# A change to a kernel

A Trainium2 kernel in raw Bass. Each change is traced through the code before it is run; then its result is given, and at the end why.

## The inputs

From the reference program:

~~~python
kernel_name = 'mk_seq_postln_d1_jaxref_r8_0adee2'
~~~

The reference program's inputs, by name, type and shape:

~~~text
L0_attn_x: float32 [4, 1024, 128]
L0_attn_Wq: float32 [128, 128]
L0_attn_Wk: float32 [128, 128]
L0_attn_Wv: float32 [128, 128]
L0_attn_Wo: float32 [128, 128]
L0_attn_Wg1: float32 [128, 8]
L0_attn_Wg2: float32 [8, 128]
L0_attn_ln_w: float32 [128]
L0_attn_ln_b: float32 [128]
L0_ffn_gate_w: float32 [128, 8]
L0_ffn_Wg: float32 [8, 128, 352]
L0_ffn_Wu: float32 [8, 128, 352]
L0_ffn_Wd: float32 [8, 352, 128]
L0_ffn_Sg: float32 [128, 176]
L0_ffn_Su: float32 [128, 176]
L0_ffn_Sd: float32 [176, 128]
~~~

## The kernel

This version passes the check below. Parts that the changes do not touch are left out, as marked.

~~~python
import math
from contextlib import ExitStack
import numpy as np
import concourse.bass as bass
from concourse import mybir
TOKENS, CH, HEADS, HD = 4096, 128, 16, 8
P = 128
H = P // 2
TILES = TOKENS // P
SEQ = 1024
BATCH_TILES = SEQ // P
EPS = 1e-5
U = 4
EXPERTS, TOP, INNER, SHARED = 8, 2, 352, 176
IC = 3
SC = 2
SLOTS = 2 * P
REGION = TOKENS + SLOTS
SLOT_TILES = (TOP * TOKENS + EXPERTS * (SLOTS - 1)) // SLOTS
DUMMY = SLOT_TILES - TOP * TOKENS // SLOTS
ROW = 132
DEST, WEIGHT = 128, 129
# ... lines 23 to 30 stand in the diff
YROWS = TOP * TOKENS + (EXPERTS + DUMMY) * SLOTS
# ... lines 32 to 46 left out
             "countdown": np.tile(EXPERTS - np.arange(EXPERTS)[None, :], (P, 1)),
# ... lines 48 to 59 left out
    rows = np.zeros(((EXPERTS + DUMMY) * SLOTS, ROW), np.int32)
# ... lines 61 to 66 left out
_, CONST_AT = constants()
CONST_W = sum(w for _, w in CONST_AT.values())
def build(nc, x, xT, Wqkv, Wg1T, Wg2, Wo, ln, gate_w, Wg, Wu, Wd, Sgu, Sd, consts, halves, indices, pads, out):
    f32, f16, i32, u32 = mybir.dt.float32, mybir.dt.float16, mybir.dt.int32, mybir.dt.uint32
    ALU, ACT, AX = mybir.AluOpType, mybir.ActivationFunctionType, mybir.AxisListType
    ctx = ExitStack()
    with ctx:
        sb = lambda n, s, d=f32: ctx.enter_context(nc.sbuf_tensor(n, s, d))
        ps = lambda n, s, d=f32: ctx.enter_context(nc.psum_tensor(n, s, d))
        sem = lambda n: ctx.enter_context(nc.semaphore(n))
        const_sb = sb("const_sb", [P, CONST_W])
        C = lambda k: const_sb[:, CONST_AT[k][0]:CONST_AT[k][0] + CONST_AT[k][1]]
        half = sb("half", [P, 2 * P + EXPERTS], f16)
        earlier_tokens, all_ones, first_places = half[:, 0:P], half[:, P:2 * P], half[:, 2 * P:]
# ... lines 81 to 93 left out
        router_w_hi = sb("router_w_hi", [P, EXPERTS], f16)
        router_w_lo = sb("router_w_lo", [P, EXPERTS], f16)
        silu_warm = sb("silu_warm", [P, 1])
        x_sb = sb("x_sb", [P, TILES, P])
        x1_rows = sb("x1_rows", [P, TILES, TOP, ROW])
        x1T = sb("x1T", [P, 2, TOKENS], f16)
# ... lines 100 to 105 left out
        v_spread = sb("v_spread", [P, VR, 2, 8, 32])
        masked_energies = sb("masked_energies", [P, 2, 4, 256])
# ... lines 108 to 110 left out
        gated_out = sb("gated_out", [P, 2, P])
        squares_out = sb("squares_out", [P, P])
        stat = sb("stat", [P, 2, 3])
        var_eps = sb("var_eps", [P, 2])
        rstd = sb("rstd", [P, 2, 2])
        x1_shift = sb("x1_shift", [P, 2])
        x_plus = sb("x_plus", [P, 2, P])
# ... lines 118 to 123 left out
        chosen = sb("chosen", [P, 2, R + 1, EXPERTS], f16)
# ... lines 125 to 137 left out
        real_tiles = sb("real_tiles", [P, U], i32)
# ... lines 139 to 145 stand in the diff
        w_down = sb("w_down", [P, EXPERTS, IC * P])
        w_hi_flat, w_lo_flat = (w[:, :, :, :].rearrange("p e g n -> p (e g n)") for w in (w_hi, w_lo))
# ... lines 148 to 156 stand in the diff
        silu_gate = arena[:, n:n + 2 * IC * SLOTS].rearrange("p (a c n) -> p a c n", a=2, c=IC)
        n += 2 * IC * SLOTS
        hidden_T = arena[:, n:n + 2 * IC * SLOTS].rearrange("p (a c n) -> p a c n", a=2, c=IC)
        n += 2 * IC * SLOTS
# ... lines 161 to 168 stand in the diff
        final_parts = sb("final_parts", [P, TILES, 6])
# ... lines 170 to 173 left out
        rows = nc.dram_tensor("rows", [(EXPERTS + 1) * REGION, ROW], f32).ap()
        ydram = nc.dram_tensor("ydram", [YROWS, P], f32).ap()
        b_in = ps("b_in", [P, 512])
        b_turn = ps("b_turn", [P, 512])
        b_es = ps("b_es", [P, 4, 512])
# ... lines 179 to 182 left out
        gate_ps = b_turn[:, 2 * P:3 * P]
# ... lines 184 to 193 stand in the diff
        sum_banks = [None] * SUMS_ON_DVE + [b_in[:, :], b_es[:, 3, :], b_turn[:, :], b_o[:, :], b_es[:, 0, :]]
        up_banks = [(b_es[:, 0, :], b_es[:, 1, :], b_es[:, 2, :]), (b_es[:, 3, :], b_turn[:, :], b_o[:, :])]
# ... lines 196 to 202 stand in the diff
        setup_dve = sem("setup_dve")
        setup_pool = sem("setup_pool")
        shared_w_padded = sem("shared_w_padded")
        weights_padded = sem("weights_padded")
# ... lines 207 to 210 left out
        v_done = sem("v_done")
# ... lines 212 to 218 left out
        products_masked = sem("products_masked")
        state_added = sem("state_added")
# ... lines 221 to 226 stand in the diff
        x_biased = sem("x_biased")
        x_summed = sem("x_summed")
# ... lines 229 to 231 left out
        x1_done = sem("x1_done")
        x1T_hi_done = sem("x1T_hi_done")
        x1T_lo_done = sem("x1T_lo_done")
        logits_read = sem("logits_read")
        marks_summed = sem("marks_summed")
        countdown_set = sem("countdown_set")
        route_step = sem("route_step")
        choice_marked = sem("choice_marked")
# ... lines 240 to 242 left out
        rank_read = sem("rank_read")
        placed = sem("placed")
        destinations_set = sem("destinations_set")
        table_step = sem("table_step")
        table_made = sem("table_made")
        table_loaded = sem("table_loaded")
        fill_rows_stored = sem("fill_rows_stored")
        dummy_rows_stored = sem("dummy_rows_stored")
        shared_gate_done = sem("shared_gate_done")
        shared_up_done = sem("shared_up_done")
        shared_silu_done = sem("shared_silu_done")
        shared_hidden_done = sem("shared_hidden_done")
        shared_y_done = sem("shared_y_done")
# ... lines 256 to 277 left out
        masked = [sem(f"masked{r}") for r in range(2)]
        slots_loaded = [sem(f"slots_loaded{k}") for k in range(U)]
        rows_scattered = [sem(f"rows_scattered{k}") for k in range(R)]
        yscaled = [sem(f"yscaled{k}") for k in range(U)]
# ... lines 282 to 301 stand in the diff
            for i in range(peel):
# ... lines 303 to 315 left out
        def _(sp):
# ... lines 317 to 323 left out
            for b in range(4):
                sp.dma_start(x_sb[:, 8 * b:8 * b + 8, :], x[SEQ * b:SEQ * (b + 1), :].rearrange("(t p) c -> p t c", p=P)).then_inc(x_loaded, 16)
            sp.dma_start(rows[EXPERTS * REGION:EXPERTS * REGION + DUMMY * SLOTS, :], pads[EXPERTS * SLOTS:, :]).then_inc(dummy_rows_stored, 16)
# ... lines 327 to 343 stand in the diff
                if t % 2 == 0:
                    load_ffn(t // 2 - XR // 2)
            sp.wait_ge(table_made, 1)
# ... lines 347 to 354 stand in the diff
            sp.wait_ge(fill_rows_stored, 16 * EXPERTS)
# ... lines 356 to 387 left out
        def _(pe):
# ... lines 389 to 410 left out
                nc.tensor.transpose(b_turn[:, 0:P], roped[:, t % KR, P:2 * P], C("identity"))
                nc.tensor.transpose(b_turn[:, P:2 * P], roped[:, t % KR, 0:P], C("identity")).then_inc(turned, 1)
# ... lines 413 to 434 left out
            def attend(t):
# ... lines 436 to 447 left out
                for j in range(2):
                    for c in range(2):
                        for g in range(4):
                            scores = masked_energies[:, t % 2, g, P * c + H * j:P * c + H * j + H]
# ... lines 452 to 457 stand in the diff
                    return
                if tile(s - 3):
                    pe.wait_ge(x_summed, s - 2)
# ... lines 461 to 464 left out
                if quad_ranked(s - 1) is not None:
                    pe.wait_ge(rank_read, quad_ranked(s - 1) + 1)
                last = None
# ... lines 468 to 496 stand in the diff
                if tile(s - 2):
# ... lines 498 to 519 stand in the diff
                    pe.wait_ge(gate_tanh_done, TILES); pe.wait_ge(turns_copied, TILES)
                if q == 1:
                    pe.wait_ge(gated, TILES)
                pe.wait_ge(shared_hidden_done, 2 * q + 2)
                if q >= 2:
# ... lines 525 to 532 stand in the diff
            nc.tensor.matmul(b_p[:, 0:P], C("center"), wo_scaled[:, :], start=True, stop=True)
# ... lines 534 to 539 left out
            for s in range(LAST_STEP + 1):
                bank_p(s)
                proj(s + 3)
                attend(s - 1)
# ... lines 544 to 557 stand in the diff
# ... lines 558 to 561 left out
                for b in range(2):
                    mm = nc.tensor.transpose(slots_T_ps[:, b * P:(b + 1) * P], slot_rows[:, k, b, 0:P], C("identity"))
# ... lines 564 to 613 left out
                nc.tensor.matmul(sum_banks[q], C("identity"), group(x_sb, q), start=True, stop=False, skip_group_check=True)
            for q in range(SUMS_ON_DVE, FINALS):
                pe.wait_ge(results_loaded[q], 32)
                nc.tensor.matmul(sum_banks[q], C("identity"), group(y0, q), start=False, stop=False, skip_group_check=True)
                nc.tensor.matmul(sum_banks[q], C("identity"), group(y1, q), start=False, stop=True, skip_group_check=True).then_inc(results_summed, 1)
        @block.scalar
        def _(act):
# ... lines 621 to 644 left out
            def turns_copy(t):
# ... lines 646 to 653 left out
                if tile(t - GR):
                    act.wait_ge(gated, t - GR + 1)
                nc.scalar.activation(gate_tanh[:, t % GR, :], gate_ps, ACT.Tanh, scale=0.5).then_inc(gate_tanh_done, 1)
# ... lines 657 to 663 stand in the diff
                if tile(t - 1):
# ... lines 665 to 671 stand in the diff
                act.wait_ge(x1_shift_done, t + 1)
                both = x_plus[:, t % 2, :].unsqueeze(1).broadcast_to([P, TOP, P])
                nc.scalar.activation(x1_rows[:, t, :, 0:P], both, ACT.Identity, scale=rstd[:, 1 - t % 2, 1:2], bias=x1_shift[:, t % 2:t % 2 + 1]).then_inc(x1_done, 1)
            def weigh(g):
                act.wait_ge(gap_done, g + 1)
                nc.scalar.activation(gap_tanh[:, :], gap[:, g % 2, :], ACT.Tanh, scale=0.5).then_inc(gap_tanh_done, 1)
                act.wait_ge(gap_tanh_done, g + 1)
                for c in range(TOP):
                    ins = nc.scalar.activation(x1_rows[:, R * g:R * g + R, c, WEIGHT:WEIGHT + 1], gap_tanh[:, :].unsqueeze(2), ACT.Copy,
                                               scale=(0.5, -0.5)[c], bias=0.5)
# ... lines 682 to 699 stand in the diff
            nc.scalar.activation(w_gate[:, :], b_p[:, P:2 * P], ACT.Copy).then_inc(setup_act, 1)
            nc.scalar.activation(rhs2[:, P:], b_p[:, 0:P], ACT.Copy, scale=math.sqrt(CH)).then_inc(setup_act, 1)
# ... lines 702 to 705 left out
            for s in range(LAST_STEP + 1):
# ... lines 707 to 713 left out
                normalise(s - 3)
# ... lines 715 to 726 stand in the diff
# ... lines 727 to 762 left out
        def _(dve):
# ... lines 764 to 783 left out
            def mask(t, r):
                if not tile(t):
                    return
                dve.wait_ge(products_done if r else energies_done, t + 1)
                if tile(t - 2):
                    dve.wait_ge(attended, t - 1)
                tri = C("tri").unsqueeze(1).unsqueeze(1).broadcast_to([P, 2, 4, H])
                nc.vector.tensor_tensor(masked_energies[:, t % 2, 2 * r:2 * r + 2, :].rearrange("p c (b n) -> p c b n", n=H),
                                        b_es[:, 2 * r:2 * r + 2, 0:256].rearrange("p c (b n) -> p c b n", n=H), tri, ALU.mult).then_inc(masked[r], 1)
            def mask_products(t):
                if not tile(t):
                    return
                dve.wait_ge(products_done, t + 1)
                if tile(t - 2):
                    dve.wait_ge(attended, t - 1); dve.wait_ge(state_added, t - 1 - (t - 1) // BATCH_TILES)
                nc.vector.tensor_tensor(products[:, t % 2, :, :], products_ps.rearrange("p (a n) -> p a n", a=2),
                                        C("own").unsqueeze(1).broadcast_to([P, 2, P]), ALU.mult).then_inc(products_masked, 1)
            def gate(t):
                if not tile(t):
                    return
                dve.wait_ge(attended, t + 1); dve.wait_ge(gate_tanh_done, t + 1)
                if tile(t - 2):
                    dve.wait_ge(bank_p_written, t - 1)
                nc.vector.scalar_tensor_tensor(out=gated_out[:, t % 2, :], in0=gate_tanh[:, t % GR, :], scalar=1.0, in1=outT,
                                               op0=ALU.add, op1=ALU.mult).then_inc(gated, 1)
            def add_x(t):
                if not tile(t):
                    return
                if t % R == 0:
                    dve.wait_ge(x_biased, t // R + 1)
# ... lines 814 to 820 stand in the diff
                    return
                dve.wait_ge(powers_done, t + 2); dve.wait_ge(x1_moments, t + 1)
                nc.vector.scalar_tensor_tensor(out=x1_shift[:, t % 2:t % 2 + 1], in0=stat[:, 1 - t % 2, 1:2], scalar=-1.0, in1=rstd[:, 1 - t % 2, 1:2],
                                               op0=ALU.mult, op1=ALU.mult).then_inc(x1_shift_done, 1)
            def x_stats(t):
                if not tile(t):
                    return
                dve.wait_ge(x_summed, t + 1)
                nc.vector.bn_stats(moment_parts[:, t % 2, :], x_plus[:, t % 2, :]).then_inc(x1_stats, 1)
            def x_moments(t):
                if not tile(t):
                    return
                dve.wait_ge(x1_stats, t + 1)
                nc.vector.bn_aggr(stat[:, 1 - t % 2, 1:3], moment_parts[:, t % 2, :]).then_inc(x1_moments, 1)
            def x1T_lo(t):
# ... lines 836 to 852 stand in the diff
                route(nc.vector.tensor_reduce(top_score[:, :], is_top[:, :, :], AX.X, ALU.max))
                route(nc.vector.tensor_tensor(one_hot[:, g % 2, 0, :, :], countdown, wide(top_score[:, :]), ALU.is_equal))
                nc.vector.scalar_tensor_tensor(out=rest_logits[:, :, :], in0=one_hot[:, g % 2, 0, :, :], scalar=FAR_BELOW, in1=logits,
# ... lines 856 to 861 stand in the diff
                route(nc.vector.tensor_reduce(top_score[:, :], is_top[:, :, :], AX.X, ALU.max))
                route(nc.vector.tensor_tensor(one_hot[:, g % 2, 1, :, :], countdown, wide(top_score[:, :]), ALU.is_equal))
            def mark(g):
# ... lines 865 to 868 left out
                if g < QUADS - 1:
                    dve.wait_ge(choice_marked, g + 1)
# ... lines 871 to 877 stand in the diff
                dve.wait_ge(rank_read, g + 1)
                with nc.allow_low_precision("whole numbers below 2^24, exact in either type"):
                    nc.vector.tensor_reduce(place[:, g, :, :], picked_places[:, :, :, :], AX.X, ALU.add).then_inc(placed, 1)
            def shared_add(q):
# ... lines 882 to 896 stand in the diff
                    nc.vector.tensor_tensor(shared_lo[:, :, 0:SHARED], shared_staged[:, :, :], shared_hi[:, :, 0:SHARED], ALU.subtract).then_inc(weights_lo_done, 1)
# ... lines 898 to 911 stand in the diff
                chain(nc.vector.tensor_copy(tile_sums[0][:, :], tiles_int[:, :]))
                for n in range(3):
                    d = 1 << n
# ... lines 915 to 920 stand in the diff
                chain(nc.vector.tensor_reduce(entry[:, 1:2], ended_tiles[:, :], AX.X, ALU.add))
# ... lines 922 to 927 left out
                chain(nc.vector.tensor_scalar(real_tiles[:, :], C("countdown")[:, EXPERTS - U:], tile_sums[3][:, EXPERTS - 1:], -1.0, ALU.add, ALU.add))
# ... lines 929 to 933 left out
            nc.vector.tensor_copy(countdown_ps, C("countdown")).then_inc(countdown_set, 1)
# ... lines 935 to 939 left out
            nc.vector.memset(w_lo_rows[:, :, INNER:], 0.0).then_inc(weights_padded, 1)
            nc.vector.memset(shared_hi[:, :, SHARED:], 0.0).then_inc(weights_padded, 1)
# ... lines 942 to 953 stand in the diff
                x_stats(s - 2)
# ... lines 955 to 964 left out
                x1T_lo(s - 4)
# ... lines 966 to 983 stand in the diff
# ... lines 984 to 1033 left out
            final_scale(FINALS - 1)
# ... lines 1035 to 1041 stand in the diff
            nc.gpsimd.memset(x1_rows[:, :, :, P:], 0.0).then_inc(setup_pool, 1)
# ... lines 1043 to 1078 left out
            def scatter(t, c):
                if t % R == 0 and c == 0:
                    pool.wait_ge(placed, t // R + 1); pool.wait_ge(weighed, t // R + 1); pool.wait_ge(destinations_set, 1)
                nc.gpsimd.indirect_dma_start(out=rows, out_offset=bass.IndirectOffsetOnAxis(ap=place[:, t // R, c, t % R:t % R + 1], axis=0),
                                             in_=x1_rows[:, t, c, :], in_offset=None).then_inc(rows_scattered[t % R], 16)
# ... lines 1084 to 1091 left out
            for s in range(LAST_STEP + 1):
# ... lines 1093 to 1100 left out
                if s < QUADS:
# ... lines 1102 to 1108 stand in the diff
                for b in range(2):
# ... lines 1110 to 1135 left out
        Sgu=_np.stack([f("Sg"), f("Su")], 1), Sd=f("Sd"),
# ... lines 1137 to 1147 left out
~~~

## The check

Each version is built for the chip and then run in the instruction-level simulator with its race detector on. The run must end, and the outputs must be finite and agree with the reference within bounds. A version can fail by a data race, a semaphore race, a deadlock, NaN or inf, wrong values, a read of memory that it has not written, or a refusal by the build. The simulator fills memory that was never written with NaN and refuses most reads of bytes that still belong to an earlier tile.

## Change 1, to the kernel above

~~~diff
--- before.py
+++ after.py
@@ -23,8 +23,7 @@
 R = 4
 QUADS = TILES // R
 XR, KR, TR, VR, GR, SR = 4, 4, 3, 5, 3, 3
-LAST_STEP = TILES + 5
-SPLIT_FROM = 10
+LAST_STEP = TILES
 FINALS, FT = 8, TILES // 8
 SUMS_ON_DVE = 3
 FINALS_ON_DVE = (5,)
@@ -139,7 +138,7 @@
         real_scatters = sb("real_scatters", [P, U], i32)
         tile_entries = sb("tile_entries", [P, 2], i32)
         tile_list = sb("tile_list", [1, 2 * P], i32)
-        FFN_LOADS = 16 * (3 + 2 + IC)
+        DOWN_LOADS = 16 * (3 + IC)
         ffn_staged = sb("ffn_staged", [P, EXPERTS, 2, INNER])
         w_hi = sb("w_hi", [P, EXPERTS, 2, IC * P], f16)
         w_lo = sb("w_lo", [P, EXPERTS, 2, IC * P], f16)
@@ -148,9 +147,9 @@
         w_hi_rows, w_lo_rows = (w[:, :, :, :].rearrange("p e g n -> p (e g) n") for w in (w_hi, w_lo))
         w_down_flat = w_down[:, :, :].rearrange("p e n -> p (e n)")
         shared_staged = sb("shared_staged", [P, 2, SHARED])
-        shared_hi = sb("shared_hi", [P, 2, SC * P], f16)
-        shared_lo = sb("shared_lo", [P, 2, SC * P], f16)
-        shared_w_down = sb("shared_w_down", [P, SC, P])
+        shared_hi = sb("shared_hi", [P, 2, P + H], f16)
+        shared_lo = sb("shared_lo", [P, 2, P + H], f16)
+        shared_w_down = sb("shared_w_down", [P, 1 + 2, P])
         arena = ffn_staged[:, :, :, :].rearrange("p e g n -> p (e g n)")
         slot_rows = arena[:, 0:U * 2 * ROW].rearrange("p (a b n) -> p a b n", a=U, b=2)
         n = U * 2 * ROW
@@ -161,8 +160,9 @@
         scaled_y = arena[:, n:n + U * 2 * P].rearrange("p (a b n) -> p a b n", a=U, b=2)
         slots_T = sb("slots_T", [P, 2, 2, SLOTS], f16)
         slot_meta = sb("slot_meta", [P, U, 2, 2])
-        shared_hidden_T = masked_energies[:, :, :, :].rearrange("p a b n -> p a (b n)").rearrange("p a (c n) -> p a c n", c=SC)
-        shared_silu_T = v_spread[:, 0:4, :, :, :].rearrange("p a c i n -> p (a c i n)").rearrange("p (a c n) -> p a c n", a=2, c=SC)
+        shared_hidden = masked_energies[:, :, :, :].rearrange("p a b n -> p a (b n)")
+        shared_silu = v_spread[:, 0:4, :, :, :].rearrange("p a c i n -> p (a c i n)").rearrange("p (a n) -> p a n", a=2)
+        first_rows, last_rows = slice(0, 512), slice(512, 768)
         x1_flat = x1_rows[:, :, :, :].rearrange("p t c n -> p (t c n)")
         y0 = x1_flat[:, 0:TILES * P].rearrange("p (t c) -> p t c", c=P)
         y1 = x1_flat[:, TILES * P:2 * TILES * P].rearrange("p (t c) -> p t c", c=P)
@@ -184,10 +184,14 @@
         projected_out = b_p[:, 0:2 * P]
         x1T_ps = b_p[:, 2 * P:3 * P]
         logits_ps = b_p[:, 3 * P:3 * P + R * EXPERTS]
+        last_projected_out = b_in[:, 0:2 * P]
+        last_logits_ps = b_in[:, 2 * P:2 * P + R * EXPERTS]
+        last_x1T_ps = b_es[:, 3, 0:P]
         rank_ps = b_p[:, 3 * P + R * EXPERTS:3 * P + 2 * R * EXPERTS]
         ends_ps = b_p[:, 3 * P + 2 * R * EXPERTS:3 * P + (2 * R + 1) * EXPERTS]
         countdown_ps = b_p[:, 3 * P + (2 * R + 1) * EXPERTS:3 * P + (2 * R + 2) * EXPERTS]
-        shared_up_banks = [b_es[:, n, :] for n in range(4)]
+        shared_gate_ps = [b_es[:, 0, :], b_es[:, 2, 0:256]]
+        shared_up_ps = [b_es[:, 1, :], b_es[:, 2, 256:512]]
         shared_y = [b_turn[:, :], b_o[:, :]]
         slots_T_ps = b_in[:, 0:SLOTS]
         y_ps = b_p[:, 0:SLOTS]
@@ -196,7 +200,8 @@
         weights_loaded = sem("weights_loaded")
         x_loaded = sem("x_loaded")
         indices_loaded = sem("indices_loaded")
-        ffn_loaded = sem("ffn_loaded")
+        up_loaded = sem("up_loaded")
+        down_loaded = sem("down_loaded")
         warm_zeroed = sem("warm_zeroed")
         setup_act = sem("setup_act")
         setup_products = sem("setup_products")
@@ -221,6 +226,10 @@
         attended = sem("attended")
         gated = sem("gated")
         bank_p_written = sem("bank_p_written")
+        last_projected = sem("last_projected")
+        last_turned = sem("last_turned")
+        last_logits = sem("last_logits")
+        last_ranked = sem("last_ranked")
         squares_summed = sem("squares_summed")
         var_eps_done = sem("var_eps_done")
         powers_done = sem("powers_done")
@@ -282,20 +291,19 @@
         y_scattered = [sem(f"y_scattered{k}") for k in range(U)]
         results_loaded = [sem(f"results_loaded{k}") for k in range(FINALS)]
         block = ctx.enter_context(nc.Block())
-        up_at = {TILES: 0, TILES + 1: 1, TILES + 3: 2, TILES + 5: 3}
-        down_at = {TILES + 2: 0, TILES + 4: 1}
-        UPS_IN_STEPS, DOWNS_IN_STEPS = len(up_at), len(down_at)
+        high_halves_at = {3 + n: n - 1 for n in range(5)} | {10 + 4 * n: 4 + n for n in range(4)}
+        low_halves_at = {4 + n: n - 1 for n in range(5)}
         def tile(t):
             return 0 <= t < TILES
         def quad_routed(s):
             t = s - 5
             return t // R if tile(t) and t % R == R - 1 else None
         def rank_step(g):
-            return R * g + R - 1 + 5 + (2 if g < QUADS - 1 else 1)
+            return R * g + R - 1 + 5 + 2
         def quad_ranked(s):
             return next((g for g in range(QUADS) if rank_step(g) == s), None)
         def quad_second(s):
-            return quad_routed(s - 1) if quad_routed(s - 1) != QUADS - 1 and quad_routed(s) != QUADS - 1 else quad_routed(s)
+            return quad_routed(s - 1)
         def summed(q, n):
             return x_sb[:, FT * q + n, :] if q < SUMS_ON_DVE else sum_banks[q][:, n * P:(n + 1) * P]
         def slot_steps(eng, body, n, after, peel):
@@ -327,17 +335,18 @@
             w_down_chunks = w_down[:, :, :].rearrange("p e (c h) -> p e c h", c=IC)
             def load_ffn(part):
                 if part == 0:
-                    sp.dma_start(shared_staged[:, :, :], Sgu).then_inc(ffn_loaded, 16)
-                    sp.dma_start(ffn_staged[:, :, 0, :], Wg.rearrange("e h i -> h e i")).then_inc(ffn_loaded, 16)
+                    sp.dma_start(shared_staged[:, :, :], Sgu).then_inc(up_loaded, 16)
+                    sp.dma_start(ffn_staged[:, :, 0, :], Wg.rearrange("e h i -> h e i")).then_inc(up_loaded, 16)
+                    sp.dma_start(ffn_staged[:, :, 1, :], Wu.rearrange("e h i -> h e i")).then_inc(up_loaded, 16)
                 if part == 1:
-                    sp.dma_start(ffn_staged[:, :, 1, :], Wu.rearrange("e h i -> h e i")).then_inc(ffn_loaded, 16)
-                    sp.dma_start(shared_w_down[:, 0, :], Sd[0:P, :]).then_inc(ffn_loaded, 16)
+                    sp.dma_start(shared_w_down[:, 0, :], Sd[0:P, :]).then_inc(down_loaded, 16)
                     sp.wait_ge(shared_w_padded, 1)
-                    sp.dma_start(shared_w_down[0:SHARED - P, 1, :], Sd[P:SHARED, :]).then_inc(ffn_loaded, 16)
+                    for h in range(2):
+                        sp.dma_start(shared_w_down[H * h:H * h + SHARED - P, 1 + h, :], Sd[P:SHARED, :]).then_inc(down_loaded, 16)
                 if part == 2:
                     for c in range(IC):
                         n = min(P, INNER - c * P)
-                        sp.dma_start(w_down_chunks[0:n, :, c, :], Wd[:, c * P:c * P + n, :].rearrange("e i h -> i e h")).then_inc(ffn_loaded, 16)
+                        sp.dma_start(w_down_chunks[0:n, :, c, :], Wd[:, c * P:c * P + n, :].rearrange("e i h -> i e h")).then_inc(down_loaded, 16)
             for t in range(XR, TILES):
                 sp.wait_ge(turned, t - XR + 1)
                 sp.dma_start(xT_ring[:, t % XR, :], xT[:, t * P:(t + 1) * P]).then_inc(xT_loaded[t % XR], 16)
@@ -347,8 +356,9 @@
             for e in range(EXPERTS):
                 end = sp.value_load(ends[0:1, e:e + 1], min_val=0, max_val=EXPERTS * REGION)
                 sp.dma_start(rows[bass.ds(end, SLOTS), :], pads[e * SLOTS:(e + 1) * SLOTS, :]).then_inc(fill_rows_stored, 16)
-            sp.wait_ge(table_made, 2)
-            sp.dma_start(tile_list[0:1, :], tile_entries[:, :]).then_inc(table_loaded, 16)
+                if e == EXPERTS // 2 - 1:
+                    sp.wait_ge(table_made, 2)
+                    sp.dma_start(tile_list[0:1, :], tile_entries[:, :]).then_inc(table_loaded, 16)
             sp.wait_ge(table_loaded, 16)
             for k in range(R):
                 sp.wait_ge(rows_scattered[k], 32 * QUADS)
@@ -452,6 +462,29 @@
                             mm = nc.tensor.matmul(outT[32 * g:32 * g + 32, H * c:H * c + H], v_spread[:, t % VR, c, 2 * g + j, :], scores,
                                                   start=False, stop=(j == 1), tile_position=(0, 32 * g), skip_group_check=True)
                 mm.then_inc(attended, 1)
+            def logits_of(t):
+                o = (last_logits_ps if t >= TILES - R else logits_ps)[:, (t % R) * EXPERTS:(t % R + 1) * EXPERTS]
+                xh, xl = x1T[:, 0, t * P:(t + 1) * P], x1T[:, 1, t * P:(t + 1) * P]
+                nc.tensor.matmul(o, xh, router_w_hi[:, :], start=True, stop=False)
+                nc.tensor.matmul(o, xl, router_w_hi[:, :], start=False, stop=False)
+                return nc.tensor.matmul(o, xh, router_w_lo[:, :], start=False, stop=True)
+            def rank_of(g):
+                pe.wait_ge(choice_marked, g + 1)
+                if g:
+                    pe.wait_ge(marks_summed, g)
+                marks = chosen[:, g % 2, 0:R, :].rearrange("p t e -> p (t e)")
+                earlier_marks = chosen[:, g % 2, R:, :].broadcast_to([P, R, EXPERTS])
+                nc.tensor.matmul(rank_ps, earlier_tokens, marks, start=True, stop=True)
+                for d in range(1, R):
+                    nc.tensor.matmul(rank_ps[:, d * EXPERTS:], all_ones, marks[:, 0:(R - d) * EXPERTS], start=False, stop=True, skip_group_check=True)
+                ranks = rank_ps.rearrange("p (t e) -> p t e", e=EXPERTS)
+                nc.tensor.matmul(ranks, all_ones, first_places.unsqueeze(1).broadcast_to([P, R, EXPERTS]), start=False, stop=True, skip_group_check=True)
+                last = nc.tensor.matmul(ranks, all_ones, earlier_marks, start=False, stop=True, skip_group_check=True)
+                if g == QUADS - 1:
+                    for t in range(R + 1):
+                        nc.tensor.matmul(ends_ps, all_ones, chosen[:, g % 2, t, :], start=(t == 0), stop=False)
+                    last = nc.tensor.matmul(ends_ps, all_ones, first_places, start=False, stop=True)
+                return last
             def bank_p(s):
                 routed = quad_routed(s - 1)
                 if not (tile(s - 2) or tile(s - 5) or quad_ranked(s) is not None):
@@ -468,29 +501,9 @@
                 if s == 5:
                     pe.wait_ge(setup_dve, 6)
                 if tile(s - 5):
-                    t = s - 5
-                    o = logits_ps[:, (t % R) * EXPERTS:(t % R + 1) * EXPERTS]
-                    xh, xl = x1T[:, 0, t * P:(t + 1) * P], x1T[:, 1, t * P:(t + 1) * P]
-                    nc.tensor.matmul(o, xh, router_w_hi[:, :], start=True, stop=False)
-                    nc.tensor.matmul(o, xl, router_w_hi[:, :], start=False, stop=False)
-                    last = nc.tensor.matmul(o, xh, router_w_lo[:, :], start=False, stop=True)
-                ranked = quad_ranked(s)
-                if ranked is not None:
-                    pe.wait_ge(choice_marked, ranked + 1)
-                    if ranked:
-                        pe.wait_ge(marks_summed, ranked)
-                    marks = chosen[:, ranked % 2, 0:R, :].rearrange("p t e -> p (t e)")
-                    earlier_marks = chosen[:, ranked % 2, R:, :].broadcast_to([P, R, EXPERTS])
-                    nc.tensor.matmul(rank_ps, earlier_tokens, marks, start=True, stop=True)
-                    for d in range(1, R):
-                        nc.tensor.matmul(rank_ps[:, d * EXPERTS:], all_ones, marks[:, 0:(R - d) * EXPERTS], start=False, stop=True, skip_group_check=True)
-                    ranks = rank_ps.rearrange("p (t e) -> p t e", e=EXPERTS)
-                    nc.tensor.matmul(ranks, all_ones, first_places.unsqueeze(1).broadcast_to([P, R, EXPERTS]), start=False, stop=True, skip_group_check=True)
-                    last = nc.tensor.matmul(ranks, all_ones, earlier_marks, start=False, stop=True, skip_group_check=True)
-                    if ranked == QUADS - 1:
-                        for t in range(R + 1):
-                            nc.tensor.matmul(ends_ps, all_ones, chosen[:, ranked % 2, t, :], start=(t == 0), stop=False)
-                        last = nc.tensor.matmul(ends_ps, all_ones, first_places, start=False, stop=True)
+                    last = logits_of(s - 5)
+                if quad_ranked(s) is not None:
+                    last = rank_of(quad_ranked(s))
                 if tile(s - 4):
                     pe.wait_ge(x1_done, s - 3)
                     last = nc.tensor.transpose(x1T_ps, x1_rows[:, s - 4, 0, 0:P], C("identity"))
@@ -498,22 +511,37 @@
                     pe.wait_ge(gated, s - 1)
                     last = nc.tensor.matmul(projected_out, gated_out[:, s % 2, :], rhs2[:, :], start=True, stop=True)
                 last.then_inc(bank_p_written, 1)
-            def shared_up(q):
-                if q == 0:
+            def project_last():
+                pe.wait_ge(v_done, TILES); pe.wait_ge(gated, TILES)
+                nc.tensor.matmul(last_projected_out, gated_out[:, (TILES - 1) % 2, :], rhs2[:, :], start=True, stop=True).then_inc(last_projected, 1)
+            def turn_last(t):
+                pe.wait_ge(products_masked, TILES); pe.wait_ge(x1_done, t + 1)
+                pe.wait_ge(x1T_hi_done, t); pe.wait_ge(x1T_lo_done, t)
+                nc.tensor.transpose(last_x1T_ps, x1_rows[:, t, 0, 0:P], C("identity")).then_inc(last_turned, 1)
+            def logits_last(t):
+                pe.wait_ge(x1T_hi_done, t + 1); pe.wait_ge(x1T_lo_done, t + 1)
+                if t == TILES - R:
+                    pe.wait_ge(x_summed, TILES); pe.wait_ge(squares_summed, TILES)
+                logits_of(t).then_inc(last_logits, 1)
+            def shared_up(q, c):
+                if q == 0 and c == 0:
                     pe.wait_ge(weights_hi_done, 1); pe.wait_ge(weights_lo_done, 1)
-                    pe.wait_ge(weights_padded, 4); pe.wait_ge(ffn_loaded, FFN_LOADS)
-                    pe.wait_ge(masked[0], TILES); pe.wait_ge(masked[1], TILES); pe.wait_ge(products_masked, TILES)
-                pe.wait_ge(x1T_lo_done, R * q + R); pe.wait_ge(x1T_hi_done, R * q + R)
-                for c in range(SC):
-                    if q:
-                        pe.wait_ge(shared_hidden_done, 2 * q - 1 + c)
-                    for gu in range(2):
-                        bank = shared_up_banks[2 * gu + c]
-                        w, wlo = shared_hi[:, gu, c * P:(c + 1) * P], shared_lo[:, gu, c * P:(c + 1) * P]
-                        xh, xl = x1T[:, 0, q * 512:(q + 1) * 512], x1T[:, 1, q * 512:(q + 1) * 512]
-                        nc.tensor.matmul(bank, w, xh, start=True, stop=False)
-                        nc.tensor.matmul(bank, w, xl, start=False, stop=False)
-                        nc.tensor.matmul(bank, wlo, xh, start=False, stop=True).then_inc(shared_up_done if gu else shared_gate_done, 1)
+                    pe.wait_ge(weights_padded, 4); pe.wait_ge(down_loaded, DOWN_LOADS)
+                    pe.wait_ge(masked[0], TILES); pe.wait_ge(masked[1], TILES)
+                if c == 0:
+                    pe.wait_ge(x1T_lo_done, R * q + R); pe.wait_ge(x1T_hi_done, R * q + R)
+                if q:
+                    pe.wait_ge(shared_hidden_done, 2 * q - 1 + c)
+                for gu, ps_of in enumerate((shared_gate_ps, shared_up_ps)):
+                    for n, (w, part) in enumerate(((shared_hi, 0), (shared_hi, 1), (shared_lo, 0))):
+                        if c == 0:
+                            mm = nc.tensor.matmul(ps_of[0], w[:, gu, 0:P], x1T[:, part, q * 512:(q + 1) * 512], start=(n == 0), stop=(n == 2))
+                        else:
+                            for h in range(2):
+                                mm = nc.tensor.matmul(ps_of[1][H * h:H * h + H, :], w[:, gu, P:], x1T[:, part, q * 512 + 256 * h:q * 512 + 256 * h + 256],
+                                                      start=(n == 0), stop=(n == 2), tile_position=(0, H * h), skip_group_check=True)
+                    if c == 0 or gu:
+                        mm.then_inc(shared_up_done if gu else shared_gate_done, 1)
             def shared_down(q):
                 k = q % 2
                 if q == 0:
@@ -525,8 +553,8 @@
                     pe.wait_ge(shared_added, q - 1)
                 for n in range(4):
                     o = shared_y[k][:, n * P:(n + 1) * P]
-                    nc.tensor.matmul(o, shared_hidden_T[:, k, 0, n * P:(n + 1) * P], shared_w_down[:, 0, :], start=True, stop=False)
-                    mm = nc.tensor.matmul(o, shared_hidden_T[:, k, 1, n * P:(n + 1) * P], shared_w_down[:, 1, :], start=False, stop=True)
+                    nc.tensor.matmul(o, shared_hidden[:, k, n * P:(n + 1) * P], shared_w_down[:, 0, :], start=True, stop=False)
+                    mm = nc.tensor.matmul(o, shared_hidden[:, k, 512 + (n % 2) * P:512 + (n % 2 + 1) * P], shared_w_down[:, 1 + n // 2, :], start=False, stop=True)
                 mm.then_inc(shared_y_done, 1)
             proj(0)
             pe.wait_ge(setup_dve, 3)
@@ -544,14 +572,30 @@
                 energies(s)
                 products_of(s)
                 turn(s + 1)
-                if s in up_at:
-                    shared_up(up_at[s])
-                if s in down_at:
-                    shared_down(down_at[s])
-            for q in range(DOWNS_IN_STEPS, QUADS - 1):
-                shared_down(q)
-                if q + 2 < QUADS:
-                    shared_up(q + 2)
+            shared_up(0, 0)
+            project_last()
+            turn_last(TILES - 3)
+            shared_up(0, 1)
+            shared_up(1, 0)
+            turn_last(TILES - 2)
+            logits_last(TILES - 4)
+            logits_last(TILES - 3)
+            pe.wait_ge(logits_read, QUADS - 1); pe.wait_ge(x1T_lo_done, TILES - 3)
+            rank_of(QUADS - 2).then_inc(last_ranked, 1)
+            shared_down(0)
+            turn_last(TILES - 1)
+            logits_last(TILES - 2)
+            shared_up(1, 1)
+            logits_last(TILES - 1)
+            shared_up(2, 0)
+            shared_down(1)
+            pe.wait_ge(rank_read, QUADS - 1)
+            rank_of(QUADS - 1).then_inc(last_ranked, 1)
+            shared_up(2, 1)
+            for q in range(3, QUADS):
+                shared_up(q, 0)
+                shared_down(q - 1)
+                shared_up(q, 1)
             def slot_turn(i, j, lag):
                 ok, t, k, r = stage(i, j, lag)
                 if not ok:
@@ -657,7 +701,7 @@
             def x1T_hi(t):
                 if not tile(t):
                     return
-                nc.scalar.activation(x1T[:, 0, t * P:(t + 1) * P], x1T_ps, ACT.Copy).then_inc(x1T_hi_done, 1)
+                nc.scalar.activation(x1T[:, 0, t * P:(t + 1) * P], last_x1T_ps if t > TILES - 4 else x1T_ps, ACT.Copy).then_inc(x1T_hi_done, 1)
             def squares(t):
                 if not tile(t):
                     return
@@ -665,7 +709,7 @@
                     act.wait_ge(squares_summed, t)
                 if tile(t - 2):
                     act.wait_ge(var_eps_done, t - 1)
-                nc.scalar.activation(squares_out[:, :], projected_out[:, 0:P], ACT.Square, accum_out=stat[:, t % 2, 0:1]).then_inc(squares_summed, 1)
+                nc.scalar.activation(squares_out[:, :], (last_projected_out if t == TILES - 1 else projected_out)[:, 0:P], ACT.Square, accum_out=stat[:, t % 2, 0:1]).then_inc(squares_summed, 1)
             def normalise(t):
                 if not tile(t):
                     return
@@ -682,18 +726,21 @@
                 ins.then_inc(weighed, 1)
             def split(e):
                 if e < 0:
-                    act.wait_ge(ffn_loaded, FFN_LOADS)
+                    act.wait_ge(up_loaded, 48)
                     nc.scalar.activation(shared_hi[:, :, 0:SHARED], shared_staged[:, :, :], ACT.Copy).then_inc(weights_hi_done, 1)
                 else:
                     nc.scalar.activation(w_hi[:, e, :, 0:INNER], ffn_staged[:, e, :, :], ACT.Copy).then_inc(weights_hi_done, 1)
-            def shared(q):
-                for c in range(SC):
-                    act.wait_ge(shared_gate_done, 2 * q + c + 1)
-                    if q >= 2:
-                        act.wait_ge(shared_hidden_done, 2 * (q - 2) + c + 1)
-                    elif q == 0 and c == 0:
-                        act.wait_ge(attended, TILES)
-                    nc.scalar.activation(shared_silu_T[:, q % 2, c, :], shared_up_banks[c], ACT.Silu).then_inc(shared_silu_done, 1)
+            def shared_gate(q, c):
+                act.wait_ge(shared_gate_done, 2 * q + c + 1)
+                if q >= 2:
+                    act.wait_ge(shared_hidden_done, 2 * (q - 2) + c + 1)
+                elif q == 0 and c == 0:
+                    act.wait_ge(attended, TILES)
+                rows = last_rows if c else first_rows
+                nc.scalar.activation(shared_silu[:, q % 2, rows], shared_gate_ps[c], ACT.Silu).then_inc(shared_silu_done, 1)
+            def turned_last(t):
+                act.wait_ge(last_turned, t - (TILES - 4))
+                x1T_hi(t)
             act.wait_ge(setup_pool, 4)
             silu_qk(0); v_copy(0)
             act.wait_ge(setup_products, 1)
@@ -715,12 +762,26 @@
                 turns_copy(s + 1)
                 if quad_ranked(s + 1) is not None:
                     weigh(quad_ranked(s + 1))
-                if s >= SPLIT_FROM and (s - SPLIT_FROM) % 2 == 0 and (s - SPLIT_FROM) // 2 <= EXPERTS:
-                    split((s - SPLIT_FROM) // 2 - 1)
-                if s in up_at:
-                    shared(up_at[s])
-            for q in range(UPS_IN_STEPS, QUADS):
-                shared(q)
+                if s in high_halves_at:
+                    split(high_halves_at[s])
+            shared_gate(0, 0)
+            act.wait_ge(last_projected, 1)
+            squares(TILES - 1)
+            turned_last(TILES - 3)
+            normalise(TILES - 2)
+            shared_gate(0, 1)
+            weigh(QUADS - 2)
+            shared_gate(1, 0)
+            turned_last(TILES - 2)
+            normalise(TILES - 1)
+            turned_last(TILES - 1)
+            shared_gate(1, 1)
+            shared_gate(2, 0)
+            weigh(QUADS - 1)
+            shared_gate(2, 1)
+            for q in range(3, QUADS):
+                shared_gate(q, 0)
+                shared_gate(q, 1)
             def slots_hi(i, j, lag):
                 ok, t, k, r = stage(i, j, lag)
                 if not ok:
@@ -814,7 +875,7 @@
                 dve.wait_ge(powers_done, t + 1)
                 if tile(t - 2):
                     dve.wait_ge(x1_done, t - 1)
-                nc.vector.scalar_tensor_tensor(out=x_plus[:, t % 2, :], in0=projected_out[:, P:2 * P], scalar=rstd[:, t % 2, 0:1], in1=x_sb[:, t, :],
+                nc.vector.scalar_tensor_tensor(out=x_plus[:, t % 2, :], in0=(last_projected_out if t == TILES - 1 else projected_out)[:, P:2 * P], scalar=rstd[:, t % 2, 0:1], in1=x_sb[:, t, :],
                                                op0=ALU.mult, op1=ALU.add).then_inc(x_summed, 1)
             def x1_shifted(t):
                 if not tile(t):
@@ -836,17 +897,23 @@
                 if not tile(t):
                     return
                 dve.wait_ge(x1T_hi_done, t + 1)
-                nc.vector.tensor_tensor(x1T[:, 1, t * P:(t + 1) * P], x1T_ps, x1T[:, 0, t * P:(t + 1) * P], ALU.subtract).then_inc(x1T_lo_done, 1)
+                nc.vector.tensor_tensor(x1T[:, 1, t * P:(t + 1) * P], last_x1T_ps if t > TILES - 4 else x1T_ps, x1T[:, 0, t * P:(t + 1) * P], ALU.subtract).then_inc(x1T_lo_done, 1)
             link = [0]
             def route(ins):
                 link[0] += 1
                 ins.then_inc(route_step, 1)
                 dve.wait_ge(route_step, link[0])
             wide = lambda a: a.unsqueeze(2).broadcast_to([P, R, EXPERTS])
-            countdown = countdown_ps.unsqueeze(1).broadcast_to([P, R, EXPERTS])
-            logits = logits_ps.rearrange("p (t e) -> p t e", e=EXPERTS)
+            def countdown_of(g):
+                return (countdown_ps if g < QUADS - 2 else C("countdown")).unsqueeze(1).broadcast_to([P, R, EXPERTS])
             def choose_first(g):
-                dve.wait_ge(bank_p_written, R * g + R - 1 + 5 - 1)
+                last = g == QUADS - 1
+                if last:
+                    dve.wait_ge(last_logits, R)
+                else:
+                    dve.wait_ge(bank_p_written, R * g + R - 1 + 5 - 1)
+                logits = (last_logits_ps if last else logits_ps).rearrange("p (t e) -> p t e", e=EXPERTS)
+                countdown = countdown_of(g)
                 route(nc.vector.tensor_reduce(top_logits[:, 0, :], logits, AX.X, ALU.max))
                 route(nc.vector.tensor_tensor(is_top[:, :, :], logits, wide(top_logits[:, 0, :]), ALU.is_equal))
                 route(nc.vector.tensor_tensor(is_top[:, :, :], is_top[:, :, :], countdown, ALU.mult))
@@ -856,6 +923,7 @@
                                                op0=ALU.mult, op1=ALU.add).then_inc(logits_read, 1)
             def choose_second(g):
                 dve.wait_ge(logits_read, g + 1)
+                countdown = countdown_of(g)
                 route(nc.vector.tensor_reduce(top_logits[:, 1, :], rest_logits[:, :, :], AX.X, ALU.max))
                 route(nc.vector.tensor_tensor(is_top[:, :, :], rest_logits[:, :, :], wide(top_logits[:, 1, :]), ALU.is_equal))
                 route(nc.vector.tensor_tensor(is_top[:, :, :], is_top[:, :, :], countdown, ALU.mult))
@@ -871,7 +939,10 @@
                     with nc.allow_low_precision("whole numbers up to 32, exact in either type"):
                         nc.vector.tensor_reduce(chosen[:, 1 - g % 2, R, :], chosen[:, g % 2, :, :].rearrange("p t e -> p e t"), AX.X, ALU.add).then_inc(marks_summed, 1)
             def locate(g):
-                dve.wait_ge(bank_p_written, rank_step(g) - 1)
+                if g < QUADS - 2:
+                    dve.wait_ge(bank_p_written, rank_step(g) - 1)
+                else:
+                    dve.wait_ge(last_ranked, g - (QUADS - 3))
                 nc.vector.tensor_tensor(picked_places[:, :, :, :], one_hot[:, g % 2, :, :, :],
                                         rank_ps.rearrange("p (t e) -> p t e", e=EXPERTS).unsqueeze(1).broadcast_to([P, TOP, R, EXPERTS]),
                                         ALU.mult).then_inc(rank_read, 1)
@@ -882,15 +953,14 @@
                 dve.wait_ge(shared_y_done, q + 1); dve.wait_ge(x1_done, R * q + R)
                 nc.vector.tensor_tensor(x_sb[:, R * q:R * q + R, :], shared_y[q % 2].rearrange("p (t c) -> p t c", t=R), x1_rows[:, R * q:R * q + R, 0, 0:P],
                                         ALU.add).then_inc(shared_added, 1)
-            def shared_hidden(q):
-                if q == 0:
+            def hide(q, c):
+                if q == 0 and c == 0:
                     dve.wait_ge(attended, TILES)
-                for c in range(SC):
-                    dve.wait_ge(shared_up_done, 2 * q + c + 1); dve.wait_ge(shared_silu_done, 2 * q + c + 1)
-                    if q >= 2 and c == 0:
-                        dve.wait_ge(shared_y_done, q - 1)
-                    nc.vector.tensor_tensor(shared_hidden_T[:, q % 2, c, :], shared_silu_T[:, q % 2, c, :],
-                                            shared_up_banks[2 + c], ALU.mult).then_inc(shared_hidden_done, 1)
+                dve.wait_ge(shared_up_done, 2 * q + c + 1); dve.wait_ge(shared_silu_done, 2 * q + c + 1)
+                if q >= 2 and c == 0:
+                    dve.wait_ge(shared_y_done, q - 1)
+                rows = last_rows if c else first_rows
+                nc.vector.tensor_tensor(shared_hidden[:, q % 2, rows], shared_silu[:, q % 2, rows], shared_up_ps[c], ALU.mult).then_inc(shared_hidden_done, 1)
             def split_lo(e):
                 dve.wait_ge(weights_hi_done, e + 2)
                 if e < 0:
@@ -898,14 +968,14 @@
                 else:
                     nc.vector.tensor_tensor(w_lo[:, e, :, 0:INNER], ffn_staged[:, e, :, :], w_hi[:, e, :, 0:INNER], ALU.subtract).then_inc(weights_lo_done, 1)
             table_link = [0]
-            def table():
-                def chain(ins):
-                    table_link[0] += 1
-                    ins.then_inc(table_step, 1)
-                    dve.wait_ge(table_step, table_link[0])
-                dve.wait_ge(bank_p_written, LAST_STEP - 1)
+            def chain(ins):
+                table_link[0] += 1
+                ins.then_inc(table_step, 1)
+                dve.wait_ge(table_step, table_link[0])
+            def table_ends():
                 chain(nc.vector.tensor_copy(base[:, :], ends_ps))
                 nc.vector.tensor_copy(ends[:, :], base[:, :]).then_inc(table_made, 1)
+            def table_sums():
                 chain(nc.vector.tensor_tensor(pair_counts[:, :], base[:, :], C("first"), ALU.subtract))
                 chain(nc.vector.tensor_scalar(counts_up[:, :], pair_counts[:, :], float(SLOTS - 1), None, ALU.add))
                 chain(nc.vector.tensor_scalar(tiles_int[:, :], counts_up[:, :], SLOTS.bit_length() - 1, None, ALU.logical_shift_right))
@@ -915,6 +985,7 @@
                     nc.vector.tensor_copy(tile_sums[n + 1][:, 0:d], tile_sums[n][:, 0:d]).then_inc(table_step, 1)
                     table_link[0] += 1
                     chain(nc.vector.tensor_tensor(tile_sums[n + 1][:, d:], tile_sums[n][:, d:], tile_sums[n][:, 0:EXPERTS - d], ALU.add))
+            def table_rows():
                 chain(nc.vector.tensor_scalar(ended[:, :], tile_sums[3][:, :], C("row"), None, ALU.is_le))
                 chain(nc.vector.tensor_tensor(ended_tiles[:, :], ended[:, :], tile_sums[0][:, :], ALU.mult))
                 chain(nc.vector.tensor_reduce(entry[:, 0:1], ended[:, :], AX.X, ALU.add))
@@ -942,12 +1013,12 @@
             nc.vector.memset(shared_lo[:, :, SHARED:], 0.0).then_inc(weights_padded, 1)
             dve.wait_ge(indices_loaded, 16); dve.wait_ge(setup_pool, 4)
             nc.vector.tensor_copy(x1_rows[:, :, :, DEST:DEST + 1].bitcast(i32), destinations[:, :].rearrange("p (t c) -> p t c", c=TOP).unsqueeze(3)).then_inc(destinations_set, 1)
-            for s in range(LAST_STEP + 1):
+            for s in range(TILES):
                 for r in range(2):
                     mask(s - 1, r)
                 mask_products(s - 1)
-                if s >= TILES - 1:
-                    split_lo(s - TILES)
+                if s in low_halves_at:
+                    split_lo(low_halves_at[s])
                 rope_add(s + 2)
                 add_x(s - 2)
                 x1_shifted(s - 3)
@@ -966,18 +1037,51 @@
                 x_moments(s - 2)
                 gate(s - 1)
                 rope_cos(s + 3)
-                if s == LAST_STEP:
-                    table()
-                if s - 1 in down_at:
-                    shared_add(down_at[s - 1])
-                if s in up_at:
-                    shared_hidden(up_at[s])
-            for q in range(DOWNS_IN_STEPS, QUADS - 1):
-                shared_add(q)
-                if q + 2 < QUADS:
-                    shared_hidden(q + 2)
-                if q + 4 < EXPERTS:
-                    split_lo(q + 4)
+            for r in range(2):
+                mask(TILES - 1, r)
+            mask_products(TILES - 1)
+            dve.wait_ge(x1T_hi_done, TILES - 3); dve.wait_ge(squares_summed, TILES - 1)
+            choose_first(QUADS - 2)
+            gate(TILES - 1)
+            add_x(TILES - 2)
+            x_stats(TILES - 2)
+            x1_shifted(TILES - 3)
+            x_moments(TILES - 2)
+            x1T_lo(TILES - 4)
+            choose_second(QUADS - 2)
+            mark(QUADS - 2)
+            hide(0, 0)
+            add_x(TILES - 1)
+            x_stats(TILES - 1)
+            x1_shifted(TILES - 2)
+            x_moments(TILES - 1)
+            x1T_lo(TILES - 3)
+            hide(0, 1)
+            x1T_lo(TILES - 2)
+            x1_shifted(TILES - 1)
+            locate(QUADS - 2)
+            hide(1, 0)
+            x1T_lo(TILES - 1)
+            choose_first(QUADS - 1)
+            hide(1, 1)
+            choose_second(QUADS - 1)
+            mark(QUADS - 1)
+            shared_add(0)
+            locate(QUADS - 1)
+            table_ends()
+            hide(2, 0)
+            hide(2, 1)
+            shared_add(1)
+            table_sums()
+            hide(3, 0)
+            hide(3, 1)
+            table_rows()
+            shared_add(2)
+            for q in range(4, QUADS):
+                hide(q, 0)
+                split_lo(q)
+                hide(q, 1)
+                shared_add(q - 1)
             def evac(i, j, lag):
                 ok, t, k, r = stage(i, j, lag)
                 if not ok:
@@ -1035,7 +1139,7 @@
         @block.gpsimd
         def _(pool):
             nc.gpsimd.memset(silu_warm[:, :], 0.0).then_inc(warm_zeroed, 1)
-            nc.gpsimd.memset(shared_w_down[:, 1, :], 0.0).then_inc(shared_w_padded, 1)
+            nc.gpsimd.memset(shared_w_down[:, 1:, :], 0.0).then_inc(shared_w_padded, 1)
             nc.gpsimd.memset(v_spread[:, :, :, :, :], 0.0).then_inc(setup_pool, 1)
             nc.gpsimd.memset(v_rows[:, :, 1, :], 0.0).then_inc(setup_pool, 1)
             nc.gpsimd.memset(stat[:, :, :], 1.0).then_inc(setup_pool, 1)
@@ -1102,7 +1206,11 @@
                     bias(s)
                 if quad_ranked(s) is not None:
                     ready += range(R * quad_ranked(s), R * quad_ranked(s) + R)
-            for t in ready:
+            powers(TILES + 1)
+            scatter(TILES - 10, 0)
+            powers(TILES + 2)
+            scatter(TILES - 10, 1)
+            for t in range(TILES - 9, TILES):
                 scatter(t, 0); scatter(t, 1)
             def scatter_results(j, n):
                 pool.wait_ge(table_made, 1); pool.wait_ge(yscaled[j], n)
~~~

### Trace

1. The diff, hunk by hunk.
- LAST_STEP goes from TILES+5 to TILES = 32, and SPLIT_FROM goes.
- `ffn_loaded` splits into `up_loaded` and `down_loaded` (DOWN_LOADS = 96).
- `shared_hi`/`shared_lo` shrink to 192 columns, and `shared_w_down` gets three chunks.
- `shared_hidden` and `shared_silu` are 768-wide views with `first_rows` and `last_rows`.
- New PSUM names: `last_projected_out`, `last_logits_ps` (b_in), `last_x1T_ps` (b_es bank 3), `shared_gate_ps`, `shared_up_ps` (b_es banks 0 to 2).
- New semaphores: `last_projected`, `last_turned`, `last_logits`, `last_ranked`.
- Step maps change: `high_halves_at`, `low_halves_at`, `rank_step`, `quad_second`.
- SP: loads regrouped, and the tile_list DMA moves inside the fill loop.
- PE: `logits_of` and `rank_of` are factored out, `shared_up(q, c)` is rewritten, and a hand-ordered tail replaces the last steps.
- ACT: `shared_gate(q, c)`, `turned_last` and a new tail.
- DVE: `hide(q, c)`, the table in three parts, a new tail.
- Pool: memset of two chunks, explicit last powers and scatters.

2. Loads. Part 0 is three DMAs on `up_loaded`, 48, which matches `act.wait_ge(up_loaded, 48)`. Parts 1 and 2 give 1 + 2 + 3 = 6 DMAs, 96 = `16 * (3 + IC)`. Each wait demands the full total, so partial counts cannot satisfy it. Part 0 is issued at t = 4, after `turned` reaches 1. The ACT wait at s = 3 can be met.

3. Weight splits. High halves run at steps 3..7 for e = -1..3, and at 10, 14, 18, 22 for e = 4..7. Low halves run at 4..8 for e = -1..3, and the DVE tail adds 4..7. `split_lo(e)` waits `weights_hi_done` e + 2, so the orders match. Every half is made once.

4. Does the column-tiled matmul have legal shapes? `w[:, gu, P:]` is 128 x 64, columns 176..191 being zeroed by the SHARED memsets. The outputs are partitions 0..63 and 64..127 at `tile_position=(0, H * h)`, over 256 columns. The Trainium skill (PSUM) says `first_mm` clears bits per bank and quadrant, so the two h groups are independent. The gate and up halves share bank 2, but the gate group is complete before the up group starts, and clearing leaves data intact. Legal.

5. Tail of bank b_p. `bank_p(32)` writes logits of tile 27, the transpose of tile 28 and the projection of tile 30. The calls for s = 2..32 make `bank_p_written` 31. `choose_first(6)` waits 27 + 5 - 1 = 31, after DVE has waited `x1T_hi_done` 29 and `squares_summed` 31, so the ACT readers of the bank are out. The countdown then comes from SBUF. `rank_of(6)` follows `logits_read` 7 and `x1T_lo_done` 29, with `x_summed` 32 already waited in `logits_last(28)`. `locate(6)` waits `last_ranked` 1. This closes.

6. Tail of the new banks. `project_last` writes b_in after `v_done` 32. `logits_last(28)` waits for both readers of that projection. `turn_last(29)` waits `products_masked` 32, and the preceding `shared_up(0, 0)` waited both `masked` counts, which covers the readers of bank 3. `turn_last(t)` then waits the hi and lo reads of tile t - 1. Whether b_in's other readers are done by `v_done` rests on lines left out.

7. Counts of the shared expert. The question is whether the new increment condition gives ACT what it waits for. PE: `if c == 0 or gu:` then `mm.then_inc(shared_up_done if gu else shared_gate_done, 1)`.
- c = 0, gu = 0: `shared_gate_done` + 1.
- c = 0, gu = 1: `shared_up_done` + 1.
- c = 1, gu = 0: the condition is false, no increment.
- c = 1, gu = 1: `shared_up_done` + 1.
So each q adds 1 to `shared_gate_done` and 2 to `shared_up_done`. The first totals 8 over q = 0..7.
ACT: `act.wait_ge(shared_gate_done, 2 * q + c + 1)` demands 1, 2, 3, 4, ... up to 16 at (7, 1). The removed version incremented once per (c, gu), which did give 16. The two no longer agree. In the printed lines only `shared_up` increments it.

8. Following the run. `shared_up(0, 0)` makes the count 1, and `shared_gate(0, 0)` passes. ACT does squares(31), waits `last_turned` 1 for tile 29, normalises tile 30, then waits 2 in `shared_gate(0, 1)`. PE has passed `shared_up(0, 1)` and enters `shared_up(1, 0)`, whose wait is `shared_hidden_done` 2*1 - 1 + 0 = 1, met by `hide(0, 0)`. Its gate matmul makes the count 2. So `shared_gate(0, 1)` passes, later than intended but after its own data, since the skill page on TensorE says matmuls complete in program order.

9. Next, ACT does `weigh(6)` and reaches `shared_gate(1, 0)`, which waits for 3. The third increment comes from `shared_up(2, 0)`. On the way there PE first meets `turn_last(30)`, two `logits_last`, `rank_of(6)`, `shared_down(0)`, then `turn_last(31)`. That last one waits `x1_done` 32 and `x1T_hi_done` 31. `x1_done` 32 comes from `normalise(TILES - 1)` and `x1T_hi_done` 31 from `turned_last(TILES - 2)`, both placed after `shared_gate(1, 0)` in ACT's program. PE therefore stops at `turn_last(31)`, and ACT stops at 2 < 3. Neither moves.

10. Could anything else release it? Even past that point, `shared_up(2, 0)` waits `shared_hidden_done` 3, from `hide(1, 0)`, which waits `shared_silu_done` 3, from the blocked `shared_gate(1, 0)`. The cycle closes a second time, and 16 is unreachable against 8 in any case.

11. Remaining places. `table_made` 1 comes from `table_ends` late in the DVE tail, and SP would only wait behind it. The Pool scatters for tiles 22 to 31 need `placed` up to 8, equally downstream of the stall. No uncovered access ahead of the stall appeared in steps 5 and 6.

12. Forecast. The banks, loads and splits before the tail hold up. The missing `shared_gate_done` increment for c = 1 stops ACT at `shared_gate(1, 0)` and PE at `turn_last(31)` on every schedule, so the run should never end. A race in hidden lines is a smaller possibility.

Verdict before the run: it deadlocks (chance of passing: 2 in 100).

### Result

The version deadlocked.

~~~text
DeadlockException: Deadlock detected!
simulate(): machine quiescent with 11 timeline(s) still parked — deadlock:
  Core 0: ACT waits for PE, PE waits for ACT.
  The program has branches, so an instruction said to be still to come may never run.
  Core 0: ACT is stuck at I-5725 (Activation, kernel.py:740): shared_gate_done (Sem160) is 2 and must be >= 3. PE I-2935 (Matmult, kernel.py:538) would add 1, but comes 25 instructions after I-2905, where PE is stuck; 5 more instructions would add to it.
  Core 0: PE is stuck at I-2905 (EventSemaphore, just before kernel.py:520): x1_done (Sem141) is 31 and must be >= 32. ACT I-5729 (Activation, kernel.py:718) would add 1, but comes 2 instructions after I-5725, where ACT is stuck.
  Core 0: SP is stuck at I-134 (TensorLoad, kernel.py:357): table_made (Sem156) is 0 and must be >= 1. DVE I-7442 (TensorCopy, kernel.py:977) would add 1, but comes 28 instructions after I-7391, where DVE is stuck; 2 more instructions would add to it.
  Core 0: DVE is stuck at I-7
~~~

## Trying a fix

Steps 7 and 9 found it: ACT holds 2 and needs `shared_gate_done` 3, while PE needs `x1_done` 32, placed behind ACT's wait. ACT must count one gate signal per q, and take `shared_up_done` for c = 1, since signalling that gate earlier would expose shared bank 2.

~~~diff
--- before.py
+++ after.py
@@ -732,5 +732,8 @@
                     nc.scalar.activation(w_hi[:, e, :, 0:INNER], ffn_staged[:, e, :, :], ACT.Copy).then_inc(weights_hi_done, 1)
             def shared_gate(q, c):
-                act.wait_ge(shared_gate_done, 2 * q + c + 1)
+                if c:
+                    act.wait_ge(shared_up_done, 2 * q + 2)
+                else:
+                    act.wait_ge(shared_gate_done, q + 1)
                 if q >= 2:
                     act.wait_ge(shared_hidden_done, 2 * (q - 2) + c + 1)
~~~

`shared_up(1, 0)` now releases `shared_gate(1, 0)` at count 2, so ACT reaches `normalise(TILES - 1)` and PE's `turn_last(31)` gets its counts. For c = 1 the wait 2 * q + 2 follows both uses of bank 2, so ACT reads it only when PE has finished writing. The printed tail then closes in order on all three engines. What remains is a race or wait resting on left-out lines, hidden until now by the deadlock. Chance of passing: 85 in 100.

The patched version passed the check.

The run confirms the repair in the simulator only, as the patched version was not run on a chip. It cures the fault: both waits now ask for counts that `shared_up` supplies. For c = 1, ACT also waits for the up half, which the shared bank calls for, so nothing of the change is given up.

## Why change 1 failed

The deciding rule, from the code, is that a wait must not exceed the increments that can precede it. Before the change, the removed `shared_up` raised `shared_gate_done` once per (q, c), so `2 * q + c + 1` was exact, and gate and up had separate banks. By the same waits a chip should hang as well, since the third increment stands behind a wait that only the parked ACT can release; not run.

The trace in hindsight. The forecast was right. One detail of step 1 is false, without effect on the verdict: `shared_hidden` and `shared_silu` are views of 1024 columns per buffer, of which `first_rows` and `last_rows` use 768. Steps 7, 8 and 9 decided it, and they hold. Step 10's second cycle is right in the code, but the run stopped earlier. Step 11 is too broad for the Pool scatters: tiles 22 and 23 belong to quad 5 and need only `placed` 6, and `scatter` makes no new wait for them, so only tiles 24 to 31 stand behind the stall; the verdict does not change. Step 6 left b_in's other readers open because their lines are left out; the deadlock does not settle that, and the patched version passing with the same tail speaks for it in the simulator.

To carry over. When a change makes an increment conditional, total the increments per loop index and recompute every wait on that semaphore; then check whether the next increment sits behind a wait on the blocked engine.
